# A change to a kernel

A Trainium2 kernel in raw Bass. Each change is traced through the code before it is run; then its result is given, and at the end why.

## The inputs

From the reference program:

~~~python
kernel_name = 'mk_lm_tower_d2_tok_ids512_r4_d45d56'
~~~

The reference program's inputs, by name, type and shape:

~~~text
x: int32 [16, 128]
L0_tok_E: float32 [30522, 128]
L0_tok_Wq: float32 [128, 16]
L0_tok_bq: float32 [16]
L0_tok_Wk: float32 [128, 16]
L0_tok_bk: float32 [16]
L0_tok_Wv: float32 [128, 16]
L0_tok_bv: float32 [16]
L0_tok_Wo: float32 [128, 128]
L0_tok_bo: float32 [128]
L0_tok_ln_g: float32 [128]
L0_tok_ln_b: float32 [128]
L0_tok_W1: float32 [128, 512]
L0_tok_b1: float32 [512]
L0_tok_W2: float32 [512, 128]
L0_tok_b2: float32 [128]
L0_attn_ip_w: float32 [128, 128]
L0_attn_ip_b: float32 [128]
L0_attn_fw_ln_g: float32 [2, 128]
L0_attn_fw_ln_b: float32 [2, 128]
L0_attn_fw_slow_w: float32 [2, 1544, 128]
L0_attn_fw_out_w: float32 [2, 128, 512]
L0_attn_ff_ln_g: float32 [128]
L0_attn_ff_ln_b: float32 [128]
L0_attn_ff_w1: float32 [512, 128]
L0_attn_ff_b1: float32 [512]
L0_attn_ff_w2: float32 [128, 512]
L0_attn_ff_b2: float32 [128]
L0_ffn_ln_in_g: float32 [128]
L0_ffn_ln_in_b: float32 [128]
L0_ffn_router_w: float32 [128, 16]
L0_ffn_router_b: float32 [16]
L0_ffn_ew1: float32 [16, 128, 512]
L0_ffn_eb1: float32 [16, 512]
L0_ffn_ew2: float32 [16, 512, 128]
L0_ffn_eb2: float32 [16, 128]
L0_ffn_sw1: float32 [128, 256]
L0_ffn_sb1: float32 [256]
L0_ffn_sw2: float32 [256, 128]
L0_ffn_sb2: float32 [128]
L0_ffn_ff_ln_g: float32 [128]
L0_ffn_ff_ln_b: float32 [128]
L0_ffn_ff_w1: float32 [128, 512]
L0_ffn_ff_b1: float32 [512]
L0_ffn_ff_w2: float32 [512, 128]
L0_ffn_ff_b2: float32 [128]
L1_attn_in_proj_w: float32 [3, 512, 128]
L1_attn_conv_w: float32 [3, 256, 4]
L1_attn_conv_b: float32 [3, 256]
L1_attn_x_proj_w: float32 [3, 64, 256]
L1_attn_dt_proj_w: float32 [3, 256, 32]
L1_attn_dt_proj_b: float32 [3, 256]
L1_attn_A_log: float32 [3, 256, 16]
L1_attn_D_param: float32 [3, 256]
L1_attn_out_proj_w: float32 [3, 128, 256]
L1_attn_ln_g: float32 [3, 128]
L1_attn_ln_b: float32 [3, 128]
L1_attn_lstm_w_ih: float32 [2, 256, 128]
L1_attn_lstm_w_hh: float32 [2, 256, 64]
L1_attn_lstm_b_ih: float32 [2, 256]
L1_attn_lstm_b_hh: float32 [2, 256]
L1_attn_fusion_w: float32 [128, 256]
L1_attn_fusion_b: float32 [128]
L1_ffn_gate_w: float32 [64, 128]
L1_ffn_w1: float32 [64, 128, 64]
L1_ffn_w3: float32 [64, 128, 64]
L1_ffn_w2: float32 [64, 64, 128]
L1_ffn_sw1: float32 [128, 128]
L1_ffn_sw3: float32 [128, 128]
L1_ffn_sw2: float32 [128, 128]
~~~

## The kernel

This version passes the check below. Parts that the changes do not touch are left out, as marked.

~~~python
import numpy as np
from contextlib import ExitStack
import concourse.bass as bass
from concourse import mybir
from concourse.bass import ds
FP32 = mybir.dt.float32
BF16 = mybir.dt.bfloat16
U32 = mybir.dt.uint32
ALU = mybir.AluOpType
ACT = mybir.ActivationFunctionType
AX = mybir.AxisListType
P = 128
BATCH = 16
D = 128
GROUPS = 4
GS = BATCH // GROUPS
GT = GS * P
# ... lines 18 to 20 left out
def open_semaphores(nc, names):
    return {n: nc.alloc_semaphore(n) for n in names.split()}
# ... lines 23 to 30 left out
        last = nc.vector.bn_stats(stats[:, j, :], psum[:, j, :])
# ... lines 32 to 35 left out
        last = nc.vector.bn_aggr(moments[:, j, :], stats[:, j, :])
# ... lines 37 to 39 left out
NORM_SEMS = "ln_stats ln_moments ln_var ln_rstd xh_done xT_mm xT_done "
# ... lines 41 to 73 left out
def token_stage(nc, io, m):
# ... lines 75 to 79 left out
    with ExitStack() as mem:
        def sb(name, shape, dt=FP32):
            return mem.enter_context(nc.sbuf_tensor(name, shape, dt))
# ... lines 83 to 118 left out
        ident = m.ident
        n_w = [0]
        with nc.Block() as block:
# ... lines 122 to 147 left out
            def _(act):
# ... lines 149 to 155 left out
                with act.Fori(0, LAYERS) as layer:
                    for g in range(GROUPS):
                        act.wait_ge(s["qk_mm"], layer * 4 + (g + 1))
                        nc.scalar.activation(qT[:, g, :], X[g][0:DH, :], ACT.Identity, bias=bqs[:, 0:1],
                                             scale=0.25).then_inc(s["q_done"], 1)
# ... lines 161 to 169 left out
                    for k in range(2):
                        dst = (h1T, hT)[k]
                        for g in range(GROUPS):
                            act.wait_ge(s["xT_mm"], layer * 8 + (4 * k + g + 1))
                            nc.scalar.activation(dst[:, g, :], X[g][:, :], ACT.Identity, bias=lngb[:, 1:2],
                                                 scale=lngb[:, 0:1]).then_inc((s["h1_ready"], s["ht_ready"])[k], 1)
# ... lines 176 to 292 left out
        def sb(name, shape, dt=FP32):
            return mem.enter_context(nc.sbuf_tensor(name, shape, dt))
# ... lines 295 to 330 left out
def ffn_stage(nc, io, m, tag, w, src, dst, func, extra=()):
# ... lines 332 to 335 left out
        def sb(name, shape, dt=FP32):
            return mem.enter_context(nc.sbuf_tensor(name, shape, dt))
# ... lines 338 to 399 left out
def delta_rule_stage(nc, io, m, w):
# ... lines 401 to 406 left out
    ITEMS = LAYERS * BATCH
# ... lines 408 to 415 left out
    with ExitStack() as mem:
        def sb(name, shape, dt=FP32):
            return mem.enter_context(nc.sbuf_tensor("fw_" + name, shape, dt))
# ... lines 419 to 443 left out
        S = [m.bank[4 + par][:, :].rearrange("p (j c) -> p j c", j=HH) for par in range(2)]
# ... lines 445 to 451 left out
        TURNS = range(ITEMS + LAG)
# ... lines 453 to 460 left out
        with nc.Block() as block:
# ... lines 462 to 498 left out
            def _(pool):
# ... lines 500 to 502 left out
                for g in range(ITEMS // GROUP):
                    pool.wait_ge(s["blocks_in"], 16 * (g + 1))
                    z = Z[:, g % 2]
                    for u in range(1, BLK - 1):
                        rows = BLK - 1 - u
# ... lines 508 to 523 left out
            def _(act):
# ... lines 525 to 554 left out
                for t in TURNS:
# ... lines 556 to 579 left out
                    if feeds(e):
                        act.wait_ge(s["tf_mm"], e + 1)
                        nc.scalar.activation(xfT[:, :], tf_ps, ACT.Identity, bias=w["ffn_gb"][:, 1:2],
                                             scale=w["ffn_gb"][:, 0:1]).then_inc(s["tf_done"], 1)
# ... lines 584 to 604 left out
            def _(dve):
# ... lines 606 to 629 left out
                def normalise(j):
                    if j > 0:
                        dve.wait_ge(s["xT_mm"], j)
                    if j < BATCH:
                        dve.wait_ge(s["rstd_done"], 1 if j < GROUP else 2)
                        mean, scale = mom[:, j, 0:1], rstd[:, j:j + 1]
                    else:
                        dve.wait_ge(s["pair_rstd"], pairs_until(j - 2))
                        mean, scale = pair_mom[:, (j - 2) % ITEMS, 1, 0:1], pair_rstd[:, (j - 2) % ITEMS, 1:2]
# ... lines 639 to 649 left out
                for t in TURNS:
# ... lines 651 to 705 left out
                    if front(b):
                        dve.wait_ge(s["out_mm"], b + 1)
                        to = m.res if b < BATCH else m.h
# ... lines 709 to 714 left out
            def _(pe):
# ... lines 716 to 757 left out
                def right_side(j):
                    if j > 0:
                        pe.wait_ge(s["o_done"], j)
                    for h in range(H):
                        last = nc.tensor.matmul(RU8[:, h, :], XT[:, j % SLOTS, h, :], vb[:, j % LAG, h, :], start=(h == 0), stop=False,
                                                skip_group_check=True)
# ... lines 764 to 846 left out
def attention_stage(nc, io, m):
    with ExitStack() as mem:
        def sb(name, shape, dt=FP32):
            return mem.enter_context(nc.sbuf_tensor("aw_" + name, shape, dt))
# ... lines 851 to 869 left out
DIN, NSTATE, NTAPS, DTR = 256, 16, 4, 32
HALVES = DIN // P
def recurrent_input_stage(nc, io, m):
    s = open_semaphores(nc, NORM_SEMS)
    with ExitStack() as mem:
        def sb(name, shape, dt=FP32):
            return mem.enter_context(nc.sbuf_tensor(name, shape, dt))
# ... lines 877 to 893 left out
GATES, HD = 4, 64
CELL = 3
# ... lines 896 to 907 left out
def mamba_input_stage(nc, io, m, z, layer, src):
    s = open_semaphores(nc, "padded in_mm in_done taps conv_done u_done")
    with ExitStack() as mem:
        def sb(name, shape, dt=FP32):
            return mem.enter_context(nc.sbuf_tensor("mi%d_%s" % (layer, name), shape, dt))
# ... lines 913 to 966 left out
def mamba_step_size_stage(nc, io, m, z, layer):
    s = open_semaphores(nc, "dbl_mm dtin_done hi_done rest_done mid_done split_done dt_mm x_done abs_done exp_done ln_done "
                            "w_done d_done t_done dt_done a_exp dtu_done")
    with ExitStack() as mem:
        def sb(name, shape, dt=FP32):
            return mem.enter_context(nc.sbuf_tensor("ms%d_%s" % (layer, name), shape, dt))
        xw, dw, db = z["xw"], z["dw"], z["db"]
        dtin = sb("dtin", [DTR, GROUPS, GT])
        rest = sb("rest", [32, GROUPS, GT])
        e, w = z["y"], z["dtu"]
        ln = sb("ln", [P, HALVES, BATCH * P])
        with nc.Block() as block:
# ... lines 979 to 994 left out
            def _(act):
                act.wait_ge(m.front_loaded, FRONT_LOADS * (layer + 1))
                nc.scalar.activation(z["a"][:, :, :], z["a_log"][:, :, :], ACT.Exp).then_inc(s["a_exp"], 1)
                for g in range(GROUPS):
                    act.wait_ge(s["dbl_mm"], g + 1)
                    nc.scalar.activation(dtin[:, g, :], m.bank[g][0:DTR, :], ACT.Copy).then_inc(s["dtin_done"], 1)
# ... lines 1001 to 1005 left out
                for f in range(HALVES):
# ... lines 1007 to 1009 left out
                    nc.scalar.activation(e[:, f, :], e[:, f, :], ACT.Exp, scale=-1.0).then_inc(s["exp_done"], 1)
# ... lines 1011 to 1013 left out
            def _(dve):
# ... lines 1015 to 1017 left out
                for g in range(GROUPS):
                    dve.wait_ge(s["dbl_mm"], g + 1)
                    nc.vector.tensor_copy(z["bc"][32:64, g, :], m.bank[g][32:64, :]).then_inc(s["hi_done"], 1)
                    dve.wait_ge(s["hi_done"], g + 1)
                    nc.vector.tensor_tensor(rest[:, g, :], m.bank[g][32:64, :], z["bc"][32:64, g, :], ALU.subtract).then_inc(s["rest_done"], 1)
                    dve.wait_ge(s["rest_done"], g + 1)
                    nc.vector.tensor_copy(z["bc"][0:32, g, :], rest[:, g, :]).then_inc(s["mid_done"], 1)
                    dve.wait_ge(s["mid_done"], g + 1)
                    nc.vector.tensor_tensor(z["bc"][64:96, g, :], rest[:, g, :], z["bc"][0:32, g, :], ALU.subtract).then_inc(s["split_done"], 1)
                dve.wait_ge(s["split_done"], GROUPS)
                for f in range(HALVES):
                    dve.wait_ge(s["exp_done"], f + 1)
                    nc.vector.tensor_scalar(w[:, f, :], e[:, f, :], 1.0, -1.0, ALU.add, ALU.add).then_inc(s["w_done"], 1)
# ... lines 1031 to 1036 left out
                    nc.vector.tensor_tensor(w[:, f, :], ln[:, f, :], e[:, f, :], ALU.add).then_inc(s["t_done"], 1)
                    dve.wait_ge(s["t_done"], f + 1)
                    nc.vector.scalar_tensor_tensor(out=z["dt"][:, f, :], in0=z["dt"][:, f, :], scalar=0.0, in1=w[:, f, :], op0=ALU.max,
                                                   op1=ALU.add).then_inc(s["dt_done"], 1)
                dve.wait_ge(s["dt_done"], HALVES)
            @block.gpsimd
            def _(pool):
                for f in range(HALVES):
                    pool.wait_ge(s["dt_done"], f + 1)
                    nc.gpsimd.tensor_tensor(z["dtu"][:, f, :], z["dt"][:, f, :], z["u"][:, f, :], ALU.mult).then_inc(s["dtu_done"], 1)
                pool.wait_ge(s["dtu_done"], HALVES)
    close_semaphores(nc, s)
# ... lines 1049 to 1081 stand in the diff
                if layer < 2:
# ... lines 1083 to 1200 stand in the diff
        w, gb = z["wo"], z["gb"]
        n = norm_buffers(sb, "mo%d" % layer)
        bank4 = [k.rearrange("p (j c) -> p j c", j=GS) for k in m.bank]
        with nc.Block() as block:
            @block.gpsimd
            def _(pool):
                norm_pool(nc, pool, n, m, s, 0)
            @block.scalar
            def _(act):
                act.wait_ge(m.back_loaded, BACK_LOADS * (layer + 1))
                norm_scale(nc, act, lambda g: m.mT[:, g, :], lambda g: m.bank[2 * g], gb, s, 0)
# ... lines 1212 to 1227 stand in the diff
                            nc.tensor.matmul(bank4[2 * g + 1][:, j, :], z["y"][:, f, cols], w[:, f, :], start=(f == 0), stop=False)
                        last = nc.tensor.matmul(bank4[2 * g + 1][:, j, :], src[:, g, j * P:(j + 1) * P], m.ident, start=False, stop=True)
                    last.then_inc(s["out_mm"], 1)
                norm_transpose(nc, pe, lambda g: bank4[2 * g], n, m, s, 0)
    close_semaphores(nc, s)
def lstm_input_stage(nc, io, m, r):
    s = open_semaphores(nc, "w_in scaled bias_done g_mm g_done")
    with ExitStack() as mem:
        def sb(name, shape, dt=FP32):
            return mem.enter_context(nc.sbuf_tensor("ls_" + name, shape, dt))
        wih = sb("wih", [P, 2, GATES * HD])
        bias = sb("bias", [P, 2, GATES])
        bsum = sb("bsum", [P, GATES])
        pre, whh = r["pre"], r["whh"]
        with nc.Block() as block:
            @block.sync
            def _(sp):
                for dst, a in [(wih[:, :, :], io["lstm_w_ih"]), (whh[:, :, :], io["lstm_w_hh"]), (bias[:, :, :], io["lstm_bias"])]:
                    sp.dma_start(dst, a).then_inc(s["w_in"], 16)
            @block.gpsimd
            def _(pool):
                nc.gpsimd.memset(r["hs"][:, 0:1, :], 0.0)
                nc.gpsimd.memset(r["cell"][:, :], 0.0)
            @block.scalar
            def _(act):
                act.wait_ge(s["bias_done"], 2)
                for g in range(GROUPS):
                    for q in range(GATES):
                        act.wait_ge(s["g_mm"], GATES * g + q + 1)
                        bank = m.bank[q][:, :].rearrange("p (b t) -> p b t", b=GS)
                        for d in range(2):
                            rows = slice(HD * d, HD * (d + 1))
# ... lines 1260 to 1262 left out
                            last = nc.scalar.activation(dst, bank[rows], ACT.Identity, bias=bsum[rows, q:q + 1],
                                                        scale=1.0 if q == CELL else 0.5)
                        last.then_inc(s["g_done"], 1)
                act.wait_ge(s["g_done"], GATES * GROUPS)
            @block.vector
            def _(dve):
# ... lines 1269 to 1272 left out
                nc.vector.tensor_tensor(bsum[:, :], bias[:, 0, :], bias[:, 1, :], ALU.add).then_inc(s["bias_done"], 1)
# ... lines 1274 to 1279 left out
            def _(pe):
                pe.wait_ge(s["w_in"], 48)
                for g in range(GROUPS):
                    for q in range(GATES):
                        if g > 0:
                            pe.wait_ge(s["g_done"], GATES * (g - 1) + q + 1)
# ... lines 1286 to 1290 left out
def lstm_output_stage(nc, m, r):
    s = open_semaphores(nc, "out_done")
# ... lines 1293 to 1296 left out
            nc.vector.tensor_scalar(by_seq[0:HD], r["hs"][0:HD, 1:P + 1, :].rearrange("p t b -> p b t"), 0.5, None, ALU.mult)
            nc.vector.tensor_scalar(by_seq[HD:P, :, ::-1], r["hs"][HD:P, 1:P + 1, :].rearrange("p t b -> p b t"), 0.5, None,
                                    ALU.mult).then_inc(s["out_done"], 1)
            dve.wait_ge(s["out_done"], 1)
    close_semaphores(nc, s)
def fusion_stage(nc, io, m):
    s = open_semaphores(nc, "w_in out_mm added")
    with ExitStack() as mem:
# ... lines 1305 to 1307 left out
        with nc.Block() as block:
# ... lines 1309 to 1313 left out
            def _(dve):
                for g in range(GROUPS):
                    dve.wait_ge(s["out_mm"], g + 1)
                    seqs = slice(GS * g, GS * (g + 1))
                    nc.vector.tensor_tensor(m.h[:, seqs, :], m.h[:, seqs, :], bank4[g], ALU.add).then_inc(s["added"], 1)
                dve.wait_ge(s["added"], GROUPS)
            @block.tensor
            def _(pe):
                pe.wait_ge(s["w_in"], 32)
                for g in range(GROUPS):
                    for j in range(GS):
                        cols = slice(j * P, (j + 1) * P)
                        nc.tensor.matmul(bank4[g][:, j, :], m.ones_row[0:1, 0:P], b[:, :], start=True, stop=False)
                        nc.tensor.matmul(bank4[g][:, j, :], m.mT[:, g, cols], w[:, 0, :], start=False, stop=False)
                        last = nc.tensor.matmul(bank4[g][:, j, :], m.lstmT[:, g * GT + j * P:g * GT + (j + 1) * P], w[:, 1, :],
                                                start=False, stop=True)
                    last.then_inc(s["out_mm"], 1)
    close_semaphores(nc, s)
def recurrent_stage(nc, io, m):
    with ExitStack() as mem:
        def sb(name, shape, dt=FP32):
            return mem.enter_context(nc.sbuf_tensor(name, shape, dt))
        m.xT = sb("xT", [P, GROUPS, GT])
        m.mT = m.xT
# ... lines 1338 to 1345 stand in the diff
                return inner.enter_context(nc.sbuf_tensor(name, shape, dt))
            m.select = sbi("select", [96, 2 * NSTATE, P], BF16)
            z = dict(u=sbi("u", [P, HALVES, BATCH * P]), gate=sbi("gate", [P, HALVES, BATCH * P]),
                                dt=sbi("dt", [P, HALVES, BATCH * P]), dtu=sbi("dtu", [P, HALVES, BATCH * P]),
                                y=sbi("y", [P, HALVES, BATCH * P]), a=sbi("a", [P, HALVES, NSTATE]),
                                bc=sbi("bc", [96, GROUPS, GT], BF16), w=sbi("mw", [P, 2 * DIN]), cw=sbi("mcw", [P, HALVES, NTAPS]),
                     cb=sbi("mcb", [P, HALVES]), xw=sbi("mxw", [P, HALVES, DTR + 2 * NSTATE]), dw=sbi("mdw", [DTR, DIN]),
                     db=sbi("mdb", [P, HALVES]), a_log=sbi("ma_log", [P, HALVES, NSTATE]), dparam=sbi("mdparam", [P, HALVES]),
                     wo=sbi("mwo", [P, HALVES, D]), gb=sbi("mgb", [P, 2]))
            selector_stage(nc, io, m, z)
            for layer in range(3):
                src = m.xT if layer == 0 else m.mT
                mamba_input_stage(nc, io, m, z, layer, src)
                mamba_step_size_stage(nc, io, m, z, layer)
                mamba_scan_stage(nc, io, m, z, r, layer)
                mamba_output_stage(nc, io, m, z, layer, src)
        lstm_output_stage(nc, m, r)
        fusion_stage(nc, io, m)
def selector_stage(nc, io, m, z):
    s = open_semaphores(nc, "w_in made")
    with nc.sbuf_tensor("which", [96, 2 * NSTATE], FP32) as which:
        with nc.Block() as block:
# ... lines 1368 to 1372 left out
            def _(dve):
                dve.wait_ge(s["w_in"], 16)
                nc.vector.tensor_copy(m.select[:, :, :], which[:, :].unsqueeze(2).to_broadcast([96, 2 * NSTATE, P])).then_inc(s["made"], 1)
                dve.wait_ge(s["made"], 1)
    close_semaphores(nc, s)
SLOT_TILE = 256
# ... lines 1379 to 1384 left out
        before=sb(tag + "_before", [P, n + 1, experts]), place=sb(tag + "_place", [P, n, experts]),
        product=sb(tag + "_product", [P, n, experts]), pos=sb(tag + "_pos", [P, 2, n]),
        iota=sb(tag + "_iota", [P, experts]), earlier=sb(tag + "_earlier", [P, P]), ones=sb(tag + "_ones", [P, P]))
def choose_two(nc, dve, r, s):
    n, E = BATCH, r["E"]
    for b in range(n):
        last = nc.vector.max(out=r["top"][:, b, :], in_=r["scores"][:, b, :])
# ... lines 1392 to 1394 left out
        last = nc.vector.max_index(r["index"][:, b, :], r["top"][:, b, :], r["scores"][:, b, :])
# ... lines 1396 to 1400 left out
        last = nc.vector.tensor_tensor(r["chosen"][k][:, :, :], r["iota"][:, :].unsqueeze(1).to_broadcast([P, n, E]),
                                       r["indexf"][:, k, :].unsqueeze(2).to_broadcast([P, n, E]), ALU.is_equal)
# ... lines 1403 to 1405 left out
    nc.vector.tensor_tensor(r["both"][:, :, :], r["chosen"][0][:, :, :], r["chosen"][1][:, :, :], ALU.add).then_inc(s["both_done"], 1)
    dve.wait_ge(s["both_done"], 1)
    for b in range(n):
        dve.wait_ge(s["before_done"], b + 1)
        nc.vector.tensor_tensor(r["before"][:, b + 1, :], r["before"][:, b, :], r["both"][:, b, :], ALU.add).then_inc(s["before_done"], 1)
# ... lines 1411 to 1413 left out
        nc.tensor.matmul(dst[:, b, :], r["earlier"][:, :], r["both"][:, b, :], start=True, stop=False, skip_group_check=True)
        last = nc.tensor.matmul(dst[:, b, :], r["ones"][:, :], r["before"][:, b, :], start=False, stop=True, skip_group_check=True)
    last.then_inc(s["count_mm"], 1)
def pick(nc, dve, r, table, s, base):
    for k in range(2):
# ... lines 1419 to 1422 left out
        nc.vector.tensor_reduce(out=r["pos"][:, k, :], in_=r["product"][:, :, :], axis=AX.X, op=ALU.add).then_inc(s["picked"], 1)
# ... lines 1424 to 1431 left out
def combine_stage(nc, io, m, tag, buffer, slots, weights, dst, gathered):
    s = open_semaphores(nc, "first_done second_done")
# ... lines 1434 to 1459 left out
def mixture1_norm_stage(nc, io, m, x):
    s = open_semaphores(nc, NORM_SEMS + "w_in")
    with ExitStack() as mem:
        def sb(name, shape, dt=FP32):
            return mem.enter_context(nc.sbuf_tensor(name, shape, dt))
# ... lines 1465 to 1498 left out
def mixture1_route_stage(nc, io, m, x):
    s = open_semaphores(nc, ROUTE_SEMS + "w_in logit_mm max_done shift_done exp_done sum_done rz_done gate_done tiles_mm tiles_done ends_done "
                            "base_done place_done slot_done te_done weights_done comb_done combT_mm combT_done bias_mm bias_done up_mm up_done down_mm down_done")
    with ExitStack() as mem:
        def sb(name, shape, dt=FP32):
            return mem.enter_context(nc.sbuf_tensor(name, shape, dt))
# ... lines 1505 to 1516 left out
        tiles, ends, base = sb("r1_tiles", [P, E1]), sb("r1_ends", [P, E1]), sb("r1_base", [P, E1])
# ... lines 1518 to 1530 left out
        with nc.Block() as block:
# ... lines 1532 to 1568 left out
                nc.vector.tensor_copy(x["weights"][:, :, :], r["top"][:, :, 0:2].rearrange("p n k -> p k n")).then_inc(s["weights_done"], 1)
# ... lines 1570 to 1612 left out
            def _(pe):
                pe.wait_ge(s["w_in"], 176)
                for t in range(BATCH):
                    nc.tensor.matmul(small[:, t, :], m.ones_row[0:1, 0:P], b[:, :], start=True, stop=False, skip_group_check=True)
                    last = nc.tensor.matmul(small[:, t, :], x["hT"][:, t // GS, t % GS * P:(t % GS + 1) * P], w[:, :], start=False, stop=True,
                                            skip_group_check=True)
# ... lines 1619 to 1647 left out
def mixture1_expert_stage(nc, io, m, x):
# ... lines 1649 to 1654 left out
    with ExitStack() as mem:
        def sb(name, shape, dt=FP32):
            return mem.enter_context(nc.sbuf_tensor(name, shape, dt))
# ... lines 1658 to 1669 left out
        with nc.Block() as block:
# ... lines 1671 to 1704 left out
            def _(dve):
                def turn(t, k):
                    dve.wait_ge(s["xT_mm"], t + 1)
                    nc.vector.tensor_scalar(xT[:, k, :].rearrange("p (j c) -> p j c", j=HT), xT_ps[k % 2], x["gb"][:, 0:1], x["gb"][:, 1:2],
                                            ALU.mult, ALU.add).then_inc(s["xT_done"], 1)
# ... lines 1710 to 1726 left out
            def _(pe):
                pe.sem_inc(s["up_done"], FC)
                def turn(t, i, k):
                    pe.wait_ge(loaded[k], i * (16 * LOADS) + 16 * LOADS)
                    for j in range(HT):
                        last = nc.tensor.transpose(xT_ps[k % 2][:, j, :], xs[:, k, j, :], m.ident)
                    last.then_inc(s["xT_mm"], 1)
# ... lines 1734 to 1762 left out
def mixture1_stage(nc, io, m):
    with ExitStack() as mem:
        def sb(name, shape, dt=FP32):
            return mem.enter_context(nc.sbuf_tensor(name, shape, dt))
# ... lines 1767 to 1777 left out
def mixture2_route_stage(nc, io, m, x):
    s = open_semaphores(nc, NORM_SEMS + ROUTE_SEMS + "w_in logit_mm scores_done sum_done eps_done rz_done norm_done over_done capped_done "
                            "valid_done slot_base slot_done shift_done weight_done up_mm silu_done gated_done down_mm down_done")
    with ExitStack() as mem:
        def sb(name, shape, dt=FP32):
            return mem.enter_context(nc.sbuf_tensor(name, shape, dt))
# ... lines 1784 to 1792 left out
        act1, gated = sb("r2_act1", [P, 2, GT]), sb("r2_gated", [P, 2, GT])
# ... lines 1794 to 1842 left out
                nc.vector.tensor_tensor(x["weights"][:, :, :], top[:, :, :], valid[:, :, :], ALU.mult).then_inc(s["weight_done"], 1)
# ... lines 1844 to 1888 left out
def mixture2_expert_stage(nc, io, m, x):
# ... lines 1890 to 1894 left out
    with ExitStack() as mem:
        def sb(name, shape, dt=FP32):
            return mem.enter_context(nc.sbuf_tensor(name, shape, dt))
# ... lines 1898 to 1901 left out
        gated = sb("e2_gated", [H2, 2, SLOT_TILE])
# ... lines 1903 to 1908 left out
        with nc.Block() as block:
# ... lines 1910 to 1937 left out
            def _(dve):
                def turn(e, k):
                    dve.wait_ge(s["xT_mm"], e + 1)
                    nc.vector.tensor_copy(xT[:, k, :].rearrange("p (j c) -> p j c", j=HT), xT_ps[k % 2]).then_inc(s["xT_done"], 1)
                def gate(e, k):
# ... lines 1943 to 1965 left out
            def _(pe):
                def turn(i, k):
                    pe.wait_ge(loaded[k], i * (16 * LOADS) + 16 * LOADS)
                    for j in range(HT):
                        last = nc.tensor.transpose(xT_ps[k % 2][:, j, :], xs[:, k, j, :], m.ident)
                    last.then_inc(s["xT_mm"], 1)
# ... lines 1972 to 1997 left out
def mixture2_stage(nc, io, m):
    with ExitStack() as mem:
        def sb(name, shape, dt=FP32):
            return mem.enter_context(nc.sbuf_tensor(name, shape, dt))
        x = dict(xh=sb("x2h", [P, BATCH, D]), slots=sb("slots2", [P, 2, BATCH], U32), targets=sb("targets2", [P, 2, BATCH], U32),
                            weights=sb("weights2", [P, 2, BATCH]))
# ... lines 2004 to 2025 left out
def setup_stage(nc, io, m):
    s = open_semaphores(nc, "zero_done const_done")
# ... lines 2028 to 2039 left out
def store_stage(nc, io, m):
    s = open_semaphores(nc, "stored")
# ... lines 2042 to 2047 left out
def program(nc, io):
    with ExitStack() as mem:
        m = Model()
        m.psum = mem.enter_context(nc.psum_tensor("psum", [P, 8, 512], FP32))
        m.bank = [m.psum[:, i, :] for i in range(8)]
        m.ident_t = mem.enter_context(nc.sbuf_tensor("ident", [P, P], FP32))
        m.ident = m.ident_t[:, :]
# ... lines 2055 to 2058 left out
        m.zeros = mem.enter_context(nc.sbuf_tensor("zeros", [P, 16 * D], FP32))
# ... lines 2060 to 2071 left out
def rows(a):
    a = np.asarray(a)
    return a.reshape(-1, P, a.shape[-1]).transpose(1, 0, 2)
def layouts(i):
# ... lines 2076 to 2087 left out
    o["L0_tok_bv"] = np.broadcast_to(i["L0_tok_bv"], (P, 16))
# ... lines 2089 to 2092 left out
    o["L0_tok_W1"] = rows(i["L0_tok_W1"].T)
    o["L0_tok_W2"] = rows(i["L0_tok_W2"])
# ... lines 2095 to 2102 left out
    o["L0_attn_ff_w2"] = rows(i["L0_attn_ff_w2"].T)
    o["L0_attn_fw_ln_g"] = i["L0_attn_fw_ln_g"][:, :, None]
    o["L0_attn_fw_ln_b"] = i["L0_attn_fw_ln_b"][:, :, None]
    slow = i["L0_attn_fw_slow_w"].reshape(2, 8, 193, D)
    o["fw_qkv"] = np.stack([slow[:, :, 64 * n:64 * n + 64].reshape(2, 512, D) for n in range(3)], 1).transpose(0, 3, 1, 2)
    o["fw_beta"] = slow[:, :, 192].transpose(0, 2, 1)
    o["fw_out"] = i["L0_attn_fw_out_w"].transpose(0, 2, 1).reshape(2, 4, P, D).transpose(0, 2, 1, 3)
    o["fw_causal"] = np.triu(np.ones((P, P), np.float32))
    for n in ("in_proj_w", "x_proj_w", "dt_proj_w", "out_proj_w"):
        o["L1_attn_" + n] = i["L1_attn_" + n].transpose(0, 2, 1)
    o["L1_attn_x_proj_w"] = o["L1_attn_x_proj_w"].reshape(3, 2, P, 64).transpose(0, 2, 1, 3)
# ... lines 2114 to 2119 stand in the diff
        o["L1_attn_" + n] = i["L1_attn_" + n][:, :, None]
    gate_order = [3, 0, 1, 2]
    o["lstm_w_ih"] = i["L1_attn_lstm_w_ih"].reshape(2, 4, 64, D)[:, gate_order].reshape(2, 256, D).transpose(2, 0, 1)
    whh = np.zeros((P, 4, P), np.float32)
    for d in range(2):
        whh[64 * d:64 * d + 64, :, 64 * d:64 * d + 64] = i["L1_attn_lstm_w_hh"][d].reshape(4, 64, 64)[gate_order].transpose(2, 0, 1)
    o["lstm_w_hh"] = whh
    o["lstm_bias"] = np.stack([i["L1_attn_lstm_b_ih"], i["L1_attn_lstm_b_hh"]]).reshape(2, 2, 4, 64)[:, :, gate_order].transpose(1, 3, 0, 2).reshape(P, 2, 4)
    o["L1_attn_fusion_w"] = rows(i["L1_attn_fusion_w"].T)
    o["L1_attn_fusion_b"] = i["L1_attn_fusion_b"].reshape(1, D)
    for n in ("ln_in_g", "ln_in_b", "sb1", "ff_ln_g", "ff_ln_b", "ff_b1"):
# ... lines 2131 to 2135 left out
    for n in ("sw2", "ff_w2"):
        o["L0_ffn_" + n] = rows(i["L0_ffn_" + n])
# ... lines 2138 to 2140 left out
    w132 = np.zeros((E2, P, 2 * H2 + D), np.float32)
# ... lines 2142 to 2145 left out
    o["iota"] = np.broadcast_to(np.arange(64, dtype=np.float32), (P, 64))
    o["earlier"] = (np.arange(P)[:, None] < np.arange(P)[None, :]).astype(np.float32)
    o["selector"] = (np.arange(96)[:, None] % 32 == np.arange(32)[None, :]).astype(np.float32)
# ... lines 2149 to 2166 left out
~~~

## The check

Each version is built for the chip and then run in the instruction-level simulator with its race detector on. The run must end, and the outputs must be finite and agree with the reference within bounds. A version can fail by a data race, a semaphore race, a deadlock, NaN or inf, wrong values, a read of memory that it has not written, or a refusal by the build. The simulator fills memory that was never written with NaN and refuses most reads of bytes that still belong to an earlier tile.

## Change 1, to the kernel above

~~~diff
--- before.py
+++ after.py
@@ -1049,33 +1049,36 @@
 def mamba_scan_stage(nc, io, m, z, r, layer):
     lstm = layer < 2
     first_step = layer * STEPS
-    CHUNKS = 2
-    CS = BATCH // CHUNKS
-    CT = CS * P
-    TURNS = CHUNKS * HALVES * NSTATE
-    s = open_semaphores(nc, "b_mm c_mm c_copied decay_done dbu_done scan_done hc_done y_mm y_done "
-                            "step_mm gates_done part_f_done part_i_done cell_done tanh_done hidden_done")
+    CHUNKS = GROUPS
+    TURNS = CHUNKS * NSTATE
+    SPLIT = GT - (256 if lstm else 192)
+    QUARTER = 32
+    s = open_semaphores(nc, "diag_done b_mm c_mm c_copied b_copied decay_done dbu_done rest_done scan_done hc_done du_mm y_mm y_done "
+                            "step_mm gates_done parts_done cell_mm cell_kept tanh_done hidden_done")
     with ExitStack() as mem:
         def sb(name, shape, dt=FP32):
             return mem.enter_context(nc.sbuf_tensor("mc%d_%s" % (layer, name), shape, dt))
-        dparam = z["dparam"]
-        dbu = sb("dbu", [P, 2, CT])
-        states = sb("states", [P, 2, CT])
-        hc = sb("hc", [P, 2, CT])
-        c_sb = sb("c_sb", [P, 2, CT])
-        b_ps = m.psum[:, 0:2, :].rearrange("p a b -> p (a b)")
-        c_ps, step_bank = m.bank[2], m.bank[3]
-        decay_ps = m.psum[:, 4:6, :].rearrange("p a b -> p (a b)")
-        decay4 = decay_ps.rearrange("p (b t) -> p b t", b=CS)
-        y_ps = m.psum[:, 6:8, :].rearrange("p a b -> p (a b)")
+        dbu = sb("dbu", [P, 2, HALVES, GT])
+        states = sb("states", [P, 2, HALVES, GT])
+        hc = sb("hc", [P, 2, HALVES, GT])
+        c_sb = sb("c_sb", [P, 2, GT])
+        b_sb = sb("b_sb", [P, 2, GT - SPLIT])
+        eye, diag = sb("eye", [P, QUARTER]), sb("diag", [P, HALVES, QUARTER])
+        half_ident = sb("half_ident", [P, P])
+        b_ps, c_ps, step_bank = m.bank[0], m.bank[1], m.bank[2]
+        decay_ps = m.psum[:, 4:6, :]
+        decay4 = decay_ps.rearrange("p f (b t) -> p f b t", b=GS)
+        y_ps = m.psum[:, 6:8, :]
         step_ps = step_bank[:, 0:GATES * BATCH]
-        gates_ps = step_bank[:, 64:64 + 3 * BATCH]
-        part_f_ps = step_bank[:, 128:128 + BATCH]
-        dt4 = z["dt"][:, :, :].rearrange("p f (b t) -> p f b t", b=BATCH)
-        bc = z["bc"][:, :, :].rearrange("p g t -> p (g t)")
-        hs, cell, fresh, part_i, tanh_cell = r["hs"], r["cell"][:, :], r["fresh"][:, :], r["part_i"][:, :], r["tanh_cell"][:, :]
+        cell_bank = m.bank[3]
+        fresh_cell_ps = cell_bank[:, 0:2 * BATCH]
+        fresh_ps, cell_ps = fresh_cell_ps[:, 0:BATCH], fresh_cell_ps[:, BATCH:]
+        tanh_ps = cell_bank[:, 64:64 + BATCH]
+        bc = z["bc"]
+        hs, gates, parts = r["hs"], r["gates"], r["parts"]
         def turn(k):
-            return k // (HALVES * NSTATE), k // NSTATE % HALVES, k % NSTATE
+            c = k // NSTATE
+            return c, slice(c * GT, (c + 1) * GT), k % NSTATE
         with nc.Block() as block:
             @block.sync
             def _(sp):
@@ -1083,118 +1086,164 @@
                     load_front(sp, io, m, z, layer + 1)
             @block.gpsimd
             def _(pool):
+                def rest(k):
+                    c, cols, n = turn(k)
+                    pool.wait_ge(s["b_copied"], k + 1)
+                    if k >= 2:
+                        pool.wait_ge(s["scan_done"], 2 * (k - 2) + 2)
+                    nc.gpsimd.tensor_tensor(dbu[:, k % 2, :, SPLIT:GT], z["dtu"][:, :, c * GT + SPLIT:(c + 1) * GT],
+                                            b_sb[:, k % 2, :].unsqueeze(1).to_broadcast([P, HALVES, GT - SPLIT]), ALU.mult).then_inc(s["rest_done"], 1)
+                rest(0)
                 for k in range(TURNS):
-                    pool.wait_ge(s["scan_done"], k + 1)
-                    pool.wait_ge(s["c_copied"], 2 * k + 2)
+                    pool.wait_ge(s["scan_done"], 2 * k + 2)
+                    pool.wait_ge(s["c_copied"], k + 1)
                     if k >= 2:
                         pool.wait_ge(s["y_mm"], k - 1)
-                    nc.gpsimd.tensor_tensor(hc[:, k % 2, :], states[:, k % 2, :], c_sb[:, k % 2, :], ALU.mult).then_inc(s["hc_done"], 1)
+                    nc.gpsimd.tensor_tensor(hc[:, k % 2], states[:, k % 2], c_sb[:, k % 2, :].unsqueeze(1).to_broadcast([P, HALVES, GT]),
+                                            ALU.mult).then_inc(s["hc_done"], 1)
+                    if k + 1 < TURNS:
+                        rest(k + 1)
             @block.scalar
             def _(act):
-                nc.scalar.activation(decay4[:, :, 0:1], dt4[:, 0, 0:CS, 0:1], ACT.Copy, scale=0.0)
+                def decay(k, f):
+                    c, cols, n = turn(k)
+                    if k >= 1:
+                        act.wait_ge(s["scan_done"], 2 * (k - 1) + f + 1)
+                    nc.scalar.activation(decay4[:, f, :, 1:P], z["dt"][:, f, cols].rearrange("p (b t) -> p b t", b=GS)[:, :, 1:P], ACT.Exp,
+                                         scale=z["a"][:, f, n:n + 1]).then_inc(s["decay_done"], 1)
+                def copy_b(k):
+                    act.wait_ge(s["b_mm"], k + 1)
+                    if k >= 2:
+                        act.wait_ge(s["rest_done"], k - 1)
+                    nc.scalar.activation(b_sb[:, k % 2, :], b_ps[:, SPLIT:GT], ACT.Copy).then_inc(s["b_copied"], 1)
+                nc.scalar.activation(decay4[:, :, :, 0:1].rearrange("p f b o -> p (f b) o"),
+                                     z["dt"][:, 0, 0:HALVES * GS].unsqueeze(2), ACT.Copy, scale=0.0)
+                if lstm:
+                    nc.scalar.activation(cell_ps, r["cell"][:, :], ACT.Copy)
+                copy_b(0)
                 for k in range(TURNS):
-                    c, f, n = turn(k)
+                    decay(k, 0)
                     if lstm:
                         act.wait_ge(s["step_mm"], k + 1)
-                        nc.scalar.activation(gates_ps, step_ps[:, 0:3 * BATCH], ACT.Tanh)
-                        nc.scalar.activation(fresh, step_ps[:, CELL * BATCH:(CELL + 1) * BATCH], ACT.Tanh).then_inc(s["gates_done"], 1)
-                    if k >= 1:
-                        act.wait_ge(s["scan_done"], k)
-                    nc.scalar.activation(decay4[:, :, 1:P], dt4[:, f, c * CS:(c + 1) * CS, 1:P], ACT.Exp,
-                                         scale=z["a"][:, f, n:n + 1]).then_inc(s["decay_done"], 1)
-                    if lstm:
-                        act.wait_ge(s["cell_done"], k + 1)
-                        nc.scalar.activation(tanh_cell, cell, ACT.Tanh, scale=0.5).then_inc(s["tanh_done"], 1)
+                        nc.scalar.activation(gates[:, :], step_ps[:, 0:3 * BATCH], ACT.Tanh)
+                        nc.scalar.activation(fresh_ps, step_ps[:, CELL * BATCH:(CELL + 1) * BATCH], ACT.Tanh).then_inc(s["gates_done"], 1)
+                    decay(k, 1)
+                    act.wait_ge(s["c_mm"], k + 1)
                     if k >= 2:
                         act.wait_ge(s["hc_done"], k - 1)
-                    for j in range(2):
-                        act.wait_ge(s["c_mm"], 2 * k + j + 1)
-                        nc.scalar.activation(c_sb[:, k % 2, j * 512:(j + 1) * 512], c_ps, ACT.Copy).then_inc(s["c_copied"], 1)
+                    nc.scalar.activation(c_sb[:, k % 2, :], c_ps, ACT.Copy).then_inc(s["c_copied"], 1)
+                    if lstm:
+                        act.wait_ge(s["cell_mm"], k + 1)
+                        nc.scalar.activation(tanh_ps, cell_ps, ACT.Tanh, scale=0.5).then_inc(s["tanh_done"], 1)
+                    if k + 1 < TURNS:
+                        copy_b(k + 1)
+                if lstm:
+                    nc.scalar.activation(r["cell"][:, :], cell_ps, ACT.Copy).then_inc(s["cell_kept"], 1)
+                    act.wait_ge(s["cell_kept"], 1)
             @block.vector
             def _(dve):
                 dve.wait_ge(m.back_loaded, BACK_LOADS * (layer + 1))
-                def finish(q):
-                    c, f = q // HALVES, q % HALVES
-                    dve.wait_ge(s["y_mm"], NSTATE * (q + 1))
-                    nc.vector.scalar_tensor_tensor(out=z["y"][:, f, c * CT:(c + 1) * CT], in0=z["u"][:, f, c * CT:(c + 1) * CT],
-                                                   scalar=dparam[:, f:f + 1], in1=y_ps, op0=ALU.mult, op1=ALU.add).then_inc(s["y_done"], 1)
+                for i in range(P // QUARTER):
+                    rows = slice(QUARTER * i, QUARTER * (i + 1))
+                    nc.vector.tensor_copy(eye[rows, :], m.ident[rows, rows])
+                nc.vector.tensor_scalar(half_ident[:, :], m.ident, 0.5, None, ALU.mult).then_inc(s["diag_done"], 1)
+                dve.wait_ge(s["diag_done"], 1)
+                for f in range(HALVES):
+                    last = nc.vector.tensor_scalar(diag[:, f, :], eye[:, :], z["dparam"][:, f:f + 1], None, ALU.mult)
+                last.then_inc(s["diag_done"], 1)
+                def finish(c):
+                    dve.wait_ge(s["y_mm"], NSTATE * (c + 1))
+                    cols = slice(c * GT, (c + 1) * GT)
+                    nc.vector.tensor_tensor(z["y"][:, :, cols], y_ps, z["gate"][:, :, cols], ALU.mult).then_inc(s["y_done"], 1)
                 for k in range(TURNS):
-                    c, f, n = turn(k)
+                    c, cols, n = turn(k)
+                    dve.wait_ge(s["b_mm"], k + 1)
+                    nc.vector.tensor_tensor(dbu[:, k % 2, :, 0:SPLIT], b_ps[:, 0:SPLIT].unsqueeze(1).to_broadcast([P, HALVES, SPLIT]),
+                                            z["dtu"][:, :, c * GT:c * GT + SPLIT], ALU.mult).then_inc(s["dbu_done"], 1)
+                    if n == 2 and c > 0:
+                        finish(c - 1)
                     if lstm:
                         dve.wait_ge(s["gates_done"], k + 1)
-                        nc.vector.scalar_tensor_tensor(out=part_f_ps, in0=gates_ps[:, 2 * BATCH:3 * BATCH], scalar=1.0, in1=cell, op0=ALU.add,
-                                                       op1=ALU.mult).then_inc(s["part_f_done"], 1)
-                        nc.vector.scalar_tensor_tensor(out=part_i, in0=gates_ps[:, BATCH:2 * BATCH], scalar=1.0, in1=fresh, op0=ALU.add,
-                                                       op1=ALU.mult).then_inc(s["part_i_done"], 1)
-                        dve.wait_ge(s["part_f_done"], k + 1)
-                        dve.wait_ge(s["part_i_done"], k + 1)
-                        nc.vector.scalar_tensor_tensor(out=cell, in0=part_f_ps, scalar=0.5, in1=part_i, op0=ALU.mult,
-                                                       op1=ALU.add).then_inc(s["cell_done"], 1)
-                    dve.wait_ge(s["b_mm"], k + 1)
-                    if k >= 2:
-                        dve.wait_ge(s["scan_done"], k - 1)
-                    nc.vector.tensor_tensor(dbu[:, k % 2, :], b_ps, z["dtu"][:, f, c * CT:(c + 1) * CT], ALU.mult).then_inc(s["dbu_done"], 1)
-                    if n == 1 and k > NSTATE:
-                        finish(k // NSTATE - 1)
-                    if lstm:
-                        dve.wait_ge(s["tanh_done"], k + 1)
-                        nc.vector.scalar_tensor_tensor(out=hs[:, first_step + k + 1, :], in0=gates_ps[:, 0:BATCH], scalar=1.0,
-                                                       in1=tanh_cell, op0=ALU.add, op1=ALU.mult).then_inc(s["hidden_done"], 1)
-                    dve.wait_ge(s["decay_done"], k + 1)
+                        nc.vector.scalar_tensor_tensor(out=parts[:, :], in0=gates[:, BATCH:3 * BATCH], scalar=1.0, in1=fresh_cell_ps, op0=ALU.add,
+                                                       op1=ALU.mult).then_inc(s["parts_done"], 1)
+                    dve.wait_ge(s["dbu_done"], k + 1)
+                    dve.wait_ge(s["rest_done"], k + 1)
                     if k >= 2:
                         dve.wait_ge(s["hc_done"], k - 1)
-                    dve.wait_ge(s["dbu_done"], k + 1)
-                    nc.vector.tensor_tensor_scan(out=states[:, k % 2, :], data0=decay_ps,
-                                                 data1=dbu[:, k % 2, :], initial=0.0, op0=ALU.mult, op1=ALU.add).then_inc(s["scan_done"], 1)
-                finish(CHUNKS * HALVES - 1)
-                dve.wait_ge(s["y_done"], CHUNKS * HALVES)
+                    for f in range(HALVES):
+                        dve.wait_ge(s["decay_done"], 2 * k + f + 1)
+                        nc.vector.tensor_tensor_scan(out=states[:, k % 2, f, :], data0=decay_ps[:, f, :], data1=dbu[:, k % 2, f, :], initial=0.0,
+                                                     op0=ALU.mult, op1=ALU.add).then_inc(s["scan_done"], 1)
+                        if lstm and f == 0:
+                            dve.wait_ge(s["tanh_done"], k + 1)
+                            nc.vector.scalar_tensor_tensor(out=hs[:, first_step + k + 1, :], in0=gates[:, 0:BATCH], scalar=1.0, in1=tanh_ps,
+                                                           op0=ALU.add, op1=ALU.mult).then_inc(s["hidden_done"], 1)
+                finish(CHUNKS - 1)
+                dve.wait_ge(s["y_done"], CHUNKS)
             @block.tensor
             def _(pe):
                 def broadcast_b(k):
-                    c, f, n = turn(k)
+                    c, cols, n = turn(k)
                     if k >= 1:
                         pe.wait_ge(s["dbu_done"], k)
-                    for j in range(2):
-                        last = nc.tensor.matmul(b_ps[:, j * 512:(j + 1) * 512], m.select[:, n, :], bc[0:96, c * CT + j * 512:c * CT + (j + 1) * 512],
-                                                start=True, stop=True)
-                    last.then_inc(s["b_mm"], 1)
-                def broadcast_c(k, j):
-                    c, f, n = turn(k)
-                    if 2 * k + j >= 1:
-                        pe.wait_ge(s["c_copied"], 2 * k + j)
-                    nc.tensor.matmul(c_ps, m.select[:, n + NSTATE, :], bc[0:96, c * CT + j * 512:c * CT + (j + 1) * 512],
-                                     start=True, stop=True).then_inc(s["c_mm"], 1)
+                        pe.wait_ge(s["b_copied"], k)
+                    nc.tensor.matmul(b_ps, m.select[:, n, :], bc[0:96, c, :], start=True, stop=True).then_inc(s["b_mm"], 1)
+                def broadcast_c(k):
+                    c, cols, n = turn(k)
+                    if k >= 1:
+                        pe.wait_ge(s["c_copied"], k)
+                    nc.tensor.matmul(c_ps, m.select[:, n + NSTATE, :], bc[0:96, c, :], start=True, stop=True).then_inc(s["c_mm"], 1)
+                def tiles(weights, src, start, stop):
+                    for f in range(HALVES):
+                        for i in range(P // QUARTER):
+                            rows = slice(QUARTER * i, QUARTER * (i + 1))
+                            to = QUARTER * ((i + f) % (P // QUARTER))
+                            last = nc.tensor.matmul(y_ps[to:to + QUARTER, f, :], weights(f)[rows, :], src(f)[rows, :], start=start, stop=stop,
+                                                    skip_group_check=True)
+                    return last
+                def skip_path(c):
+                    if c > 0:
+                        pe.wait_ge(s["y_done"], c)
+                    else:
+                        pe.wait_ge(s["diag_done"], 2)
+                    tiles(lambda f: diag[:, f, :], lambda f: z["u"][:, f, c * GT:(c + 1) * GT], True, False).then_inc(s["du_mm"], 1)
                 def accumulate(k):
-                    c, f, n = turn(k)
+                    c, cols, n = turn(k)
+                    if n == 0:
+                        skip_path(c)
                     pe.wait_ge(s["hc_done"], k + 1)
-                    if n == 0 and k > 0:
-                        pe.wait_ge(s["y_done"], k // NSTATE)
-                    for j in range(2):
-                        last = nc.tensor.matmul(y_ps[:, j * 512:(j + 1) * 512], m.ident, hc[:, k % 2, j * 512:(j + 1) * 512],
-                                                start=(n == 0), stop=(n == NSTATE - 1), skip_group_check=True)
-                    last.then_inc(s["y_mm"], 1)
+                    tiles(lambda f: eye[:, :], lambda f: hc[:, k % 2, f, :], False, n == NSTATE - 1).then_inc(s["y_mm"], 1)
                 def lstm_step(k):
                     if k >= 1:
                         pe.wait_ge(s["hidden_done"], k)
                     nc.tensor.matmul(step_ps, m.ident, r["pre"][:, first_step + k, :, :].rearrange("p q b -> p (q b)"),
                                      start=True, stop=False, skip_group_check=True)
                     for q in range(GATES):
-                        last = nc.tensor.matmul(step_ps[:, q * BATCH:(q + 1) * BATCH], r["whh"][:, q, :], hs[:, first_step + k, :],
-                                                start=False, stop=(q == GATES - 1), skip_group_check=True)
+                        for d in range(2):
+                            rows = slice(HD * d, HD * (d + 1))
+                            last = nc.tensor.matmul(step_ps[rows, q * BATCH:(q + 1) * BATCH], r["whh"][rows, q, rows], hs[rows, first_step + k, :],
+                                                    start=False, stop=(q == GATES - 1), skip_group_check=True)
                     last.then_inc(s["step_mm"], 1)
+                def lstm_cell(k):
+                    pe.wait_ge(s["parts_done"], k + 1)
+                    nc.tensor.matmul(cell_ps, half_ident[:, :], parts[:, BATCH:2 * BATCH], start=True, stop=False, skip_group_check=True)
+                    nc.tensor.matmul(cell_ps, m.ident, parts[:, 0:BATCH], start=False, stop=True, skip_group_check=True).then_inc(s["cell_mm"], 1)
+                broadcast_b(0)
                 for k in range(TURNS):
                     if lstm:
                         lstm_step(k)
-                    broadcast_b(k)
-                    broadcast_c(k, 0)
+                    broadcast_c(k)
                     if k >= 2:
                         accumulate(k - 2)
-                    broadcast_c(k, 1)
+                    if lstm:
+                        lstm_cell(k)
+                    if k + 1 < TURNS:
+                        broadcast_b(k + 1)
                 accumulate(TURNS - 2)
                 accumulate(TURNS - 1)
     close_semaphores(nc, s)
 def mamba_output_stage(nc, io, m, z, layer, src):
-    s = open_semaphores(nc, NORM_SEMS + "gated out_mm")
+    s = open_semaphores(nc, NORM_SEMS + "out_mm")
     with ExitStack() as mem:
         def sb(name, shape, dt=FP32):
             return mem.enter_context(nc.sbuf_tensor("mo%d_%s" % (layer, name), shape, dt))
@@ -1212,16 +1261,12 @@
                 act.wait_ge(s["xT_done"], GROUPS)
             @block.vector
             def _(dve):
-                for g in range(GROUPS):
-                    cols = slice(g * GT, (g + 1) * GT)
-                    nc.vector.tensor_tensor(z["y"][:, :, cols], z["y"][:, :, cols], z["gate"][:, :, cols], ALU.mult).then_inc(s["gated"], 1)
                 dve.wait_ge(s["out_mm"], GROUPS)
                 norm_vector(nc, dve, lambda g: bank4[2 * g + 1], n, s, 0)
             @block.tensor
             def _(pe):
                 pe.wait_ge(m.back_loaded, BACK_LOADS * (layer + 1))
                 for g in range(GROUPS):
-                    pe.wait_ge(s["gated"], g + 1)
                     for j in range(GS):
                         cols = slice(g * GT + j * P, g * GT + (j + 1) * P)
                         for f in range(HALVES):
@@ -1338,8 +1383,7 @@
         m.lstmT = m.zeros
         recurrent_input_stage(nc, io, m)
         r = dict(pre=sb("ls_pre", [P, P, GATES, BATCH]), hs=sb("ls_hs", [P, P + 1, BATCH]), whh=sb("ls_whh", [P, GATES, P]),
-                 fresh=sb("ls_fresh", [P, BATCH]), cell=sb("ls_cell", [P, BATCH]), tanh_cell=sb("ls_tanh", [P, BATCH]),
-                 part_i=sb("ls_part_i", [P, BATCH]))
+                 cell=sb("ls_cell", [P, BATCH]), gates=sb("ls_gates", [P, 3 * BATCH]), parts=sb("ls_parts", [P, 2 * BATCH]))
         lstm_input_stage(nc, io, m, r)
         with ExitStack() as inner:
             def sbi(name, shape, dt=FP32):
@@ -2114,6 +2158,9 @@
     o["L1_attn_out_proj_w"] = o["L1_attn_out_proj_w"].reshape(3, 2, P, D).transpose(0, 2, 1, 3)
     o["L1_attn_conv_w"] = i["L1_attn_conv_w"].reshape(3, 2, P, 4).transpose(0, 2, 1, 3)
     o["L1_attn_A_log"] = i["L1_attn_A_log"].reshape(3, 2, P, 16).transpose(0, 2, 1, 3)
+    on = (np.arange(P) - 32) % P
+    o["L1_attn_in_proj_w"] = np.concatenate([o["L1_attn_in_proj_w"][:, :, :3 * P], o["L1_attn_in_proj_w"][:, :, 3 * P + on]], 2)
+    o["L1_attn_out_proj_w"] = np.stack([o["L1_attn_out_proj_w"][:, :, 0], o["L1_attn_out_proj_w"][:, on, 1]], 2)
     for n in ("conv_b", "dt_proj_b", "D_param"):
         o["L1_attn_" + n] = i["L1_attn_" + n].reshape(3, 2, P).transpose(0, 2, 1)
     for n in ("ln_g", "ln_b"):
~~~

### Trace

1. Hunks in order.
 - Scan header: four chunks of 512 columns, both halves per turn, `TURNS = 64`. `SPLIT` is 256 or 320. New `b_sb`, `eye`, `diag`, `half_ident`. Banks: b 0, c 1, step 2, cell 3, decay 4-5, y 6-7.
 - Pool: `rest(k)` fills the tail of `dbu`; `hc` covers both halves.
 - Scalar: `decay(k, f)`, `copy_b`, fresh and tanh go to bank 3, cell lives in PSUM.
 - Vector: identity pieces, gated `finish`, `parts`, two scans per turn.
 - Tensor: 32x32 tiles into y, D*u by matmul, 64-row LSTM tiles, `lstm_cell`.
 - Output stage: gate multiply and `gated` removed.
 - `r`: `gates`, `parts` replace `fresh`, `tanh_cell`, `part_i`.
 - Layouts: `on = (np.arange(P) - 32) % P` rotates the gate columns and the out_proj rows of half 1.

2. Space. `dbu`, `states` and `hc` stay at 2*2*512*4 = 8192 bytes each. `c_sb` falls from 8192 to 4096. `b_sb` is at most 2048, `eye` 128, `diag` 256, `half_ident` 512. The stage shrinks. `r` gains 64 bytes (320 against 256).

3. Does half 1 land on the right channels? `to = QUARTER * ((i + f) % 4)`: for f=1, rows 0:32 go to 32:64 and rows 96:128 go to 0:32. Partition p then holds channel p-32. Gate columns `3 * P + on` give the same channel. `[:, on, 1]` on (3,128,2,D) gives (3,128,D), and the stack restores (3,128,2,D). All three agree.

4. Tile arithmetic. `eye[rows, :] = m.ident[rows, rows]` is a 32x32 identity in each quadrant; `diag` scales its rows by `dparam`. The product is D*u, then the sixteen hc terms add, then `finish` multiplies by the gate. That matches the removed two-step form. The first write of a chunk has start=True in each of four quadrants of banks 6 and 7. The Trainium skill (PSUM page) says this clears bits per bank and quadrant, so no tile clears another's. For a given bank and quadrant the row tile is always the same i, so no two row tiles meet in one bank × quadrant.

5. LSTM algebra. `gates[:, 16:48]` is (i, f); `fresh_cell_ps` is (fresh, cell). parts = ((i+1)*fresh, (f+1)*cell), and the cell is 0.5*parts1 + parts0, as before. In the step tiles, the omitted off-diagonal 64x64 blocks of `whh` are zero by `layouts`. First cell: `activation(cell_ps, r["cell"])` precedes the Tanh that raises `gates_done`; `r["cell"]` comes from the memset or the prior layer's `cell_kept`. Every byte read has a writer.

6. Bank 3 ordering. The cell matmul k waits for `parts_done` k+1, so Vector has finished fresh and cell. Tanh k waits for `cell_mm` k+1. Fresh k+1 needs `step_mm` k+2, which needs `hidden_done` k+1, so Vector has left `tanh_ps`, `gates` and `parts`. Writes in bank 3 are all ordered.

7. Was a needed wait lost on `dbu`? The old `scan_done` wait before `dbu` is gone. At k=2 slot 0 is rewritten; scan 0 must be over. In trip 1 Vector waited `rest_done` >= 2; `rest(1)` follows `hc(0)` on Pool, which waited `scan_done` >= 2. In general `rest_done` k comes after hc(k-2), hence after both scans of k-2. A chain closes it.

8. Other slots. `rest(2)` waits `scan_done` 2. `copy_b(2)` waits `rest_done` 1, freeing `b_sb` slot 0. `c_sb` waits `hc_done` k-1. `hc` waits `y_mm` k-1. `states` waits `hc_done` k-1. Decay of bank 4+f waits `scan_done` 2(k-1)+f+1, so Scalar may write bank 4 while Vector scans bank 5, but never the same bank.

9. Deadlock? Trip 0: `broadcast_b(0)` leads to `copy_b(0)`, `rest(0)` and dbu; step and decay lead to parts, cell matmul and tanh; scan 0 then hidden. Trip 18: dbu needs `b_mm` 19, issued in trip 17. `finish(0)` for k=18 (c=1, n=2) waits `y_mm` 16, reached by accumulate(15) in trip 17. PE trip 18 then runs accumulate(16), whose `skip_path` waits `y_done` 1, after issuing step 18 and c 18. No cycle. Last trip: accumulate(62), accumulate(63), `finish(3)` waits 64, and `y_done` 4 ends it.

10. Setup order. PE waits `diag_done` >= 2 before `diag` and `eye`. `half_ident` is covered by `parts_done`, whose producer follows Vector's own wait on `diag_done` 1. `diag_done` has one raising engine.

11. Operand rules. The dbu product takes PSUM b and SBUF dtu. `parts` takes SBUF gates and PSUM. Hidden takes SBUF gates and PSUM tanh. Each has one PSUM tensor input. Pool touches only SBUF. `(f b)` in decay merges, since 4*128 = 512. PSUM writes are fp32.

12. Are two engines in one bank at once? After `b_mm`, Vector reads `b_ps[:, 0:SPLIT]` and Scalar reads `b_ps[:, SPLIT:GT]`, both bank 0, all quadrants, unordered. At the end Scalar reads `cell_ps` while Vector may read `tanh_ps`, both bank 3. The Trainium skill (PSUM page) says even read against read collides on silicon. No bytes are written in either pair, so they are not a race over data; whether the check's detector counts read against read is not shown. The PE rewrite of bank 0 waits on both `dbu_done` and `b_copied`. This remains the open risk.

13. Output stage. `y` is already gated; Vector waited `y_done` 4 before its block ended, so dropping `gated` leaves the read ordered. `z["gate"]` was written in the input stage.

14. Weighing: values, slots, counts and space hold. The riskiest new access is the paired read of bank 0. `pe.wait_ge(s["b_copied"], k)` beside `dbu_done` closes it against the next write, leaving only the read-against-read question. A pass is the likelier forecast, with a bank conflict as the alternative.

Verdict before the run: it passes the check (chance of passing: 66 in 100).

### Result

The version failed with a data race.

~~~text
PsumBankConflict: PSUM bank conflict (core 0): Activation READ(psum) and the earlier DVE READ(psum) both use PSUM bank 0, partitions 0-31, and nothing orders them: the earlier instruction is DVE instruction #1685 and engine Activation is only synchronized with DVE instructions through #1677.
Prior Instruction I-13379 : DVE TensorTensor wait:S[b_mm]>=1 out=[dt.float32@mc0_dbu_set:[[2048, 128], [512, 2], [1, 256]]] in=[dt.float32@psum_set:[[4096, 128], [0, 2], [1, 256]], dt.float32@dtu_set:[[4096, 128], [2048, 2], [1, 256]]] op=AluOpType.mult  update:S[dbu_done]++1
Current Instruction I-12412 : ACT Activation wait:S[b_mm]>=1 out=[dt.float32@mc0_b_sb_set:[[512, 128], [1, 256]]] in=[dt.float32@psum_set+256:[[4096, 128], [1, 256]], 0, 1, 0] func=ActivationFunctionType.Copy  update:S[b_copied]++1
~~~

## Trying a fix

Step 12 named this pair: Activation's `copy_b(0)` reads columns 256 on of bank 0, while DVE instruction #1685, the `dbu` product, reads columns 0 to 255. Both wait only for `b_mm` >= 1. This repair orders the two readers in every turn. Its second pair, `cell_ps` against `tanh_ps` in bank 3, gets an order too.

~~~diff
--- before.py
+++ after.py
@@ -1139,4 +1139,5 @@
                         copy_b(k + 1)
                 if lstm:
+                    act.wait_ge(s["hidden_done"], TURNS)
                     nc.scalar.activation(r["cell"][:, :], cell_ps, ACT.Copy).then_inc(s["cell_kept"], 1)
                     act.wait_ge(s["cell_kept"], 1)
@@ -1158,5 +1159,5 @@
                 for k in range(TURNS):
                     c, cols, n = turn(k)
-                    dve.wait_ge(s["b_mm"], k + 1)
+                    dve.wait_ge(s["b_copied"], k + 1)
                     nc.vector.tensor_tensor(dbu[:, k % 2, :, 0:SPLIT], b_ps[:, 0:SPLIT].unsqueeze(1).to_broadcast([P, HALVES, SPLIT]),
                                             z["dtu"][:, :, c * GT:c * GT + SPLIT], ALU.mult).then_inc(s["dbu_done"], 1)
~~~

`b_copied` k+1 follows `b_mm` k+1, so the product still sees its matmul and now follows the copy. The next copy needs `b_mm` k+2, hence `dbu_done` k+1. Copy k+1 needs only turn k's tanh and earlier Pool work, so no cycle appears. The last `hidden_done` is 64 and needs no later Scalar instruction. Counts and space stay. The remaining risk is a hidden fault in the 32-row or 64-row matmul tiles, or in left-out lines. Chance of passing: 80 in 100.

The patched version passed the check.

The pass confirms the order on bank 0, and the patch cures the fault, though it was not run on a chip. It gives up the overlap of Scalar's copy with Vector's `dbu` product. The `hidden_done` wait rests on the code: no run tested it alone. The forecast's "needs only turn k's tanh and earlier Pool work" is false: copy k+1 also waits for `b_mm` k+2, hence for `dbu_done` k+1.

## Why change 1 failed

The PSUM page of the Trainium skill gives the rule: two engines on one bank × quadrant conflict, reads and disjoint columns included. Before the change Vector alone read `b_ps`, and Scalar's copy read `c_ps` in another bank. A chip would be harmed too when the reads overlap: the skill reports the collision error and wrong data for colliding readers. This kernel on a chip is not run.

The trace in hindsight. Step 12 set the pair aside: "No bytes are written in either pair, so they are not a race over data; whether the check's detector counts read against read is not shown". The result reports it under the heading of a data race, and the skill page that the step cites counts reads against reads. Step 14 rightly said that the PE wait on `b_copied` closes the pair only against the next write, but it still made a pass the likelier forecast.

Step 12's second pair is also real by the same rule: the final `activation(r["cell"][:, :], cell_ps` follows only the last tanh, while Vector's last hidden step reads `tanh_ps`. The failing run stopped before it, so no message shows this pair. The patched version orders it with `act.wait_ge(s["hidden_done"], TURNS)`.

Step 2 miscounted `r`: `cell`, `gates` and `parts` take 64 + 192 + 128 = 384 bytes against 256, a gain of 128, not 64. Nothing turns on that.

To carry over. When a change splits the reading of one PSUM bank × quadrant between Vector and Scalar, look for a wait that orders the two readers themselves. Disjoint columns, read-only access and a later wait on PE do not order them.
